# A change to a kernel

A Trainium2 kernel in Tile. Each change is traced through the code before it is run; then its result is given, and at the end why.

## The inputs

From the reference program:

~~~python
kernel_name = 'mk_prb_d1_jaxref_r2_11a9bf'
_drawn_inputs = setup_inputs
def setup_inputs(seed: int=0):
    np.random.seed(seed)
    _w = jnp.asarray
    def _L0_attn_setup():
        import jax, jax.numpy as jnp
        import numpy as np
        B, S, E = (2, 1024, 512)
        H, W_SIZE = (16, 128)
        D = E // H
        key = jax.random.key(seed)
        ks = jax.random.split(key, 7)
        std = 1.0 / np.sqrt(E)
        return {'x': jax.random.normal(ks[0], (B, S, E), dtype=jnp.float32), 'Wq': jax.random.normal(ks[1], (E, E), dtype=jnp.float32) * std, 'bq': jax.random.normal(ks[2], (E,), dtype=jnp.float32) * std, 'Wk': jax.random.normal(ks[3], (E, E), dtype=jnp.float32) * std, 'bk': jax.random.normal(ks[4], (E,), dtype=jnp.float32) * std, 'Wv': jax.random.normal(ks[5], (E, E), dtype=jnp.float32) * std, 'bv': jax.random.normal(ks[6], (E,), dtype=jnp.float32) * std}
    _L0_attn_in = _L0_attn_setup()
    def _L0_ffn_setup():
        import math
        import jax, jax.numpy as jnp
        import numpy as np
        CAPACITY_FACTOR = 1.25
        key = jax.random.key(seed)
        ks = jax.random.split(key, 5)
        B, S, H, F, E = (4, 2048, 512, 512, 32)
        scale_in = 1.0 / math.sqrt(H)
        scale_mid = 1.0 / math.sqrt(F)
        return {'x': jax.random.normal(ks[0], (B, S, H), dtype=jnp.float32), 'w_router': jax.random.normal(ks[1], (H, E), dtype=jnp.float32) * scale_in, 'w_gate': jax.random.normal(ks[2], (E, H, F), dtype=jnp.float32) * scale_in, 'w_up': jax.random.normal(ks[3], (E, H, F), dtype=jnp.float32) * scale_in, 'w_down': jax.random.normal(ks[4], (E, F, H), dtype=jnp.float32) * scale_mid}
    _L0_ffn_in = _L0_ffn_setup()
    _d = {'L0_attn_x': _L0_attn_in['x'], 'L0_attn_Wq': _L0_attn_in['Wq'], 'L0_attn_bq': _L0_attn_in['bq'], 'L0_attn_Wk': _L0_attn_in['Wk'], 'L0_attn_bk': _L0_attn_in['bk'], 'L0_attn_Wv': _L0_attn_in['Wv'], 'L0_attn_bv': _L0_attn_in['bv'], 'L0_ffn_w_router': _L0_ffn_in['w_router'], 'L0_ffn_w_gate': _L0_ffn_in['w_gate'], 'L0_ffn_w_up': _L0_ffn_in['w_up'], 'L0_ffn_w_down': _L0_ffn_in['w_down']}
    _x0 = _d['L0_attn_x']
    _d['L0_attn_x'] = jax.random.normal(jax.random.fold_in(jax.random.key(seed), 1), (8, 1024, 512), dtype=_x0.dtype)
    del _x0
    return _d
def setup_inputs(seed=0):
    import zlib
    import numpy as np
    out = dict(_drawn_inputs(seed))
    spreads = {}
    factors = {'L0_attn_Wq': 2.833, 'L0_attn_bq': 8.0, 'L0_attn_bk': 8.0, 'L0_attn_bv': 8.0}
    for name, (base, spread) in spreads.items():
        noise = np.random.default_rng([zlib.crc32(name.encode()), seed]).standard_normal(out[name].shape)
        drawn = base * np.exp(spread * noise) if base else spread * noise
        out[name] = jnp.asarray(drawn.astype(out[name].dtype))
    for name, factor in factors.items():
        out[name] = (out[name] * factor).astype(out[name].dtype)
    return out
~~~

## The kernel

This version passes the check below.

~~~python
from contextlib import ExitStack
import concourse.bass as bass
import concourse.tile as tile
from concourse import mybir
from concourse.masks import make_identity
from concourse._compat import with_exitstack
F32 = mybir.dt.float32
F32R = mybir.dt.float32r
I32 = mybir.dt.int32
AF = mybir.ActivationFunctionType
ALU = mybir.AluOpType
AX = mybir.AxisListType
PSUM = bass.MemoryType.PSUM
DRAM = bass.MemoryType.DRAM
P = 128
D = 32
LN_EPS = 1e-5
STEP, STEP1 = 5200.0, 7500.0
FAR = float(1 << 22)
@with_exitstack
def kernel_body(
    ctx: ExitStack,
    tc: tile.TileContext,
    x: bass.AP,
    wqkv: list,
    bqk: bass.AP,
    bv: bass.AP,
    w_router: bass.AP,
    w_gate: bass.AP,
    w_up: bass.AP,
    w_down: bass.AP,
    out: bass.AP,
    B: int,
):
    nc = tc.nc
    T, E = x.shape
    S = T // B
    NE = w_router.shape[1]
    FF = w_gate.shape[2]
    NT = S // P
    KC = E // P
    FC = FF // P
    NCK = E // D
    TPB = P // NCK
    U = 512
    NU = T // U
    PU = U // P
    HS = NT // 2
    C = -(-5 * T // (4 * NE))
    QN = -(-C // P)
    QROWS = [min(P, C - q * P) for q in range(QN)]
    ROWS = P * NE * QN
    scale = D ** -0.5
    const = ctx.enter_context(tc.tile_pool(name="const", bufs=1))
    dram = ctx.enter_context(tc.tile_pool(name="dram", bufs=1, space=DRAM))
    xn_d = dram.tile([T, E], F32, name="xn_d")
    tab_d = dram.tile([ROWS, 2], I32, name="tab_d")
    ident = const.tile([P, P], F32, name="ident")
    make_identity(nc, ident)
    ones = const.tile([P, P], F32, name="ones")
    nc.gpsimd.memset(ones, 1.0)
    eps = const.tile([P, 1], F32, name="eps")
    nc.gpsimd.memset(eps, LN_EPS)
    mask = const.tile([P, 3 * P], F32, name="mask")
    nc.gpsimd.memset(mask, 1.0)
    nc.gpsimd.affine_select(
        out=mask[:, 0:P], in_=mask[:, 0:P], pattern=[[1, P]], compare_op=ALU.is_ge,
        fill=0.0, base=0, channel_multiplier=-1,
    )
    nc.gpsimd.affine_select(
        out=mask[:, 2 * P :], in_=mask[:, 2 * P :], pattern=[[-1, P]], compare_op=ALU.is_gt,
        fill=0.0, base=0, channel_multiplier=1,
    )
    tri = mask[:, 0:P]
    eid = const.tile([P, NE], F32, name="eid")
    nc.gpsimd.iota(
        eid, pattern=[[1, NE]], base=-NE, channel_multiplier=0, allow_small_or_imprecise_dtypes=True
    )
    pair = const.tile([P, B * NT, 2], I32, name="pair")
    pair_f = pair.bitcast(F32)
    nc.gpsimd.iota(pair[:, :, 0], pattern=[[P, B * NT]], base=0, channel_multiplier=1)
    row_i = const.tile([P, B * NT], I32, name="row_i")
    count = const.tile([P, NE], F32, name="count")
    nc.gpsimd.memset(count, 0.0)
    far_keys = const.tile([P, HS, 2, 2], F32, name="far_keys")
    nc.gpsimd.memset(far_keys, float(S - 3 * P - 1))
    nc.gpsimd.memset(far_keys[:, 0, :, 0], float(S - 2 * P - 1))
    nc.gpsimd.memset(far_keys[:, HS - 1, :, 1], float(S - 2 * P - 1))
    tab = const.tile([P, NE * QN, 2], I32, name="tab")
    nc.gpsimd.memset(tab, 0)
    nc.gpsimd.iota(tab[:, :, 0], pattern=[[1, NE * QN]], base=T, channel_multiplier=NE * QN)
    tab_rows = tab_d.rearrange("(p r) c -> p r c", p=P)
    def load_raw(pool, w, name):
        t = pool.tile([P, KC, E], F32, tag="raw", name=f"raw_{name}")
        nc.sync.dma_start(out=t, in_=w.rearrange("(k p) f -> p k f", p=P))
        return t
    def split(pool, tag, name, raw):
        hi = pool.tile([P, KC, E], F32R, tag=f"{tag}h", name=f"{name}_h")
        lo = pool.tile([P, KC, E], F32R, tag=f"{tag}l", name=f"{name}_l")
        for h in range(2):
            ks = slice(h * KC // 2, (h + 1) * KC // 2)
            nc.scalar.copy(hi[:, ks], raw[:, ks])
            nc.vector.tensor_sub(lo[:, ks], raw[:, ks], hi[:, ks].bitcast(F32))
        return hi, lo
    with ExitStack() as ph:
        wp = ph.enter_context(tc.tile_pool(name="wqkv", bufs=1))
        xp = ph.enter_context(tc.tile_pool(name="xp", bufs=2))
        xtp = ph.enter_context(tc.tile_pool(name="xtp", bufs=1))
        stg = ph.enter_context(tc.tile_pool(name="stg", bufs=2))
        stk = ph.enter_context(tc.tile_pool(name="stk", bufs=2))
        vp = ph.enter_context(tc.tile_pool(name="vp", bufs=2))
        prob = ph.enter_context(tc.tile_pool(name="prob", bufs=2))
        ptp = ph.enter_context(tc.tile_pool(name="ptp", bufs=1))
        rout = ph.enter_context(tc.tile_pool(name="rout", bufs=1))
        small = ph.enter_context(tc.tile_pool(name="small", bufs=3))
        ps_s = ph.enter_context(tc.tile_pool(name="ps_s", bufs=3, space=PSUM))
        ps_t = ph.enter_context(tc.tile_pool(name="ps_t", bufs=2, space=PSUM))
        ps_o = ph.enter_context(tc.tile_pool(name="ps_o", bufs=1, space=PSUM))
        ps_m = ph.enter_context(tc.tile_pool(name="ps_m", bufs=2, space=PSUM))
        waiting = []
        turn = [0]
        def later(fn, turns):
            waiting.append((turn[0] + turns, fn))
        def tick():
            turn[0] += 1
            for item in [w for w in waiting if w[0] <= turn[0]]:
                waiting.remove(item)
                item[1]()
        mv_of = {}
        def stats(b, tiles):
            if b not in mv_of:
                mv_of[b] = small.tile([P, NT, 2], F32, tag="mv", name=f"mv_{b}", bufs=2)
            for t in tiles:
                xt = xp.tile([P, E], F32, tag="x", name=f"xs_{b}_{t}")
                nc.sync.dma_start(out=xt, in_=x[b * S + t * P : b * S + (t + 1) * P, :])
                yield
                st = small.tile([P, 6], F32, tag="st", name=f"st_{b}_{t}")
                nc.vector.bn_stats(st, xt)
                nc.vector.bn_aggr(mv_of[b][:, t, :], st)
                yield
            ts = slice(tiles[0], tiles[-1] + 1)
            nc.scalar.activation(mv_of[b][:, ts, 1], mv_of[b][:, ts, 1], AF.Sqrt, bias=eps)
            nc.vector.reciprocal(mv_of[b][:, ts, 1], mv_of[b][:, ts, 1])
            yield
        def norm(b, tiles):
            mv = mv_of[b]
            for t in tiles:
                rows = slice(b * S + t * P, b * S + (t + 1) * P)
                xt = xp.tile([P, E], F32, tag="x", name=f"xl_{b}_{t}")
                nc.sync.dma_start(out=xt, in_=x[rows, :])
                yield
                xn = xp.tile([P, E], F32, tag="xn", name=f"xn_{b}_{t}")
                nc.vector.tensor_scalar(
                    xn, xt, mv[:, t, 0:1], mv[:, t, 1:2], ALU.subtract, ALU.mult
                )
                nc.gpsimd.tensor_add(xt, xt, xn)
                yield
                nc.sync.dma_start(out=xn_d[rows, :], in_=xn)
                nc.sync.dma_start(out=out[rows, :], in_=xt)
                yield
        def layer_norm(b, tiles):
            yield from stats(b, tiles)
            yield from norm(b, tiles)
        TR, MM = 109, 216
        w_sb = []
        routes = []
        lg_of = {}
        qk_of, v_of = {}, {}
        def project(u):
            b, n0 = u * U // S, u * U % S // P
            xh = xtp.tile([P, KC, U], F32R, tag="xh", name=f"xh_{u}")
            xl = xtp.tile([P, KC, U], F32R, tag="xl", name=f"xl_{u}")
            def load_xn(t):
                xn = xp.tile([P, E], F32, tag="xr", name=f"xr_{u}_{t}")
                nc.sync.dma_start(out=xn, in_=xn_d[u * U + t * P : u * U + (t + 1) * P, :])
                xns.append(xn)
            xns = []
            for t in range(2):
                load_xn(t)
            yield 0
            for t in range(PU):
                xn = xns[t]
                pt = ps_m.tile([P, KC, P], F32, tag="m", name=f"ptx_{u}_{t}")
                for k in range(KC):
                    nc.tensor.transpose(pt[:, k, :], xn[:, k * P : (k + 1) * P], ident)
                ts = slice(t * P, (t + 1) * P)
                nc.scalar.copy(xh[:, :, ts], pt)
                nc.vector.tensor_sub(xl[:, :, ts], pt, xh[:, :, ts].bitcast(F32))
                if t + 2 < PU:
                    load_xn(t + 2)
                yield KC * TR
            qk_of[u] = []
            for i in range(2):
                qk_d = dram.tile([2, E, U], F32, name=f"qk_{u}_{i}")
                qk_of[u].append(qk_d)
                wh, wl = w_sb[i]
                for cb in range(KC):
                    fs = slice(cb * P, (cb + 1) * P)
                    pm = ps_m.tile([P, U], F32, tag="m", name=f"pm_{u}_{i}_{cb}")
                    for k in range(KC):
                        for j, (l, r) in enumerate(((wh, xh), (wh, xl), (wl, xh))):
                            nc.tensor.matmul(
                                pm, l[:, k, fs], r[:, k, :],
                                start=(k == 0 and j == 0), stop=(k == KC - 1 and j == 2),
                            )
                        if k == KC - 1:
                            st = stg.tile([P, 2, U], F32R, tag="st", name=f"st_{u}_{i}_{cb}")
                            bias = bqk_sb[:, i, cb : cb + 1]
                            nc.scalar.activation(st[:, 0], pm, AF.Identity, bias=bias)
                            nc.vector.scalar_tensor_tensor(
                                st[:, 1], pm, bias, st[:, 0].bitcast(F32), ALU.add, ALU.subtract
                            )
                            later(lambda o=qk_d[:, fs, :].rearrange("h p t -> p h t"), s=st.bitcast(F32):
                                  nc.sync.dma_start(out=o, in_=s), 2)
                        yield 3 * MM
            wh, wl = w_sb[2]
            v_d = dram.tile([U, E], F32, name=f"v_{u}")
            v_of[u] = v_d
            for t in range(PU):
                ts = slice(t * P, (t + 1) * P)
                pm = ps_m.tile([P, E], F32, tag="m", name=f"pv_{u}_{t}")
                for k in range(KC):
                    for j, (l, r) in enumerate(((xh, wh), (xh, wl), (xl, wh))):
                        nc.tensor.matmul(
                            pm, l[:, k, ts], r[:, k, :],
                            start=(k == 0 and j == 0), stop=(k == KC - 1 and j == 2),
                        )
                    if k == KC - 1:
                        vs = stg.tile([P, E], F32, tag="vs", name=f"vs_{u}_{t}", bufs=1)
                        nc.vector.tensor_tensor(vs, pm, bv_sb, ALU.add)
                        later(lambda o=v_d[ts, :], s=vs: nc.sync.dma_start(out=o, in_=s), 2)
                    yield 3 * MM
            if b not in lg_of:
                lg_of[b] = rout.tile([P, NT, NE], F32, tag="lg", name=f"lg_{b}", bufs=2)
            pl = ps_m.tile([2 * NE, U], F32, tag="m", name=f"pl_{u}")
            for k in range(KC):
                for j, r in enumerate((xh, xl)):
                    nc.tensor.matmul(
                        pl, wr_sb[:, k, :], r[:, k, :],
                        start=(k == 0 and j == 0), stop=(k == KC - 1 and j == 1),
                    )
                if k % 2:
                    yield 4 * MM
            lt = stg.tile([2 * NE, U], F32, tag="vs", name=f"lt_{u}", bufs=1)
            nc.scalar.copy(lt, pl)
            yield 0
            pg = ps_m.tile([P, PU, 2, NE], F32, tag="m", name=f"pg_{u}")
            for t in range(PU):
                nc.tensor.transpose(
                    pg[:, t].rearrange("p h e -> p (h e)"), lt[:, t * P : (t + 1) * P],
                    ident[: 2 * NE, : 2 * NE],
                )
            lg = lg_of[b][:, n0 : n0 + PU, :]
            nc.scalar.copy(lg, pg[:, :, 1, :])
            nc.vector.tensor_tensor(lg, lg, pg[:, :, 0, :], ALU.add)
            yield PU * TR
            if n0 + PU == NT:
                routes.append(route(b))
        def route(b):
            lg = lg_of.pop(b)
            def wide(v):
                return v.unsqueeze(2).to_broadcast([P, NT, NE])
            red = small.tile([P, NT], F32, tag="red", name=f"red_{b}")
            nc.vector.tensor_reduce(red, lg, AX.X, ALU.max)
            pr = rout.tile([P, NT, NE], F32, tag="pr", name=f"pr_{b}")
            nc.vector.tensor_tensor(pr, lg, wide(red), ALU.subtract)
            yield
            nc.scalar.activation(pr, pr, AF.Exp)
            yield
            nc.vector.tensor_reduce(red, pr, AX.X, ALU.add)
            nc.vector.reciprocal(red, red)
            nc.vector.tensor_tensor(pr, pr, wide(red), ALU.mult)
            gate = small.tile([P, NT], F32, tag="gate", name=f"gate_{b}")
            nc.vector.tensor_reduce(gate, pr, AX.X, ALU.max)
            cols = slice(b * NT, (b + 1) * NT)
            nc.gpsimd.tensor_copy(pair_f[:, cols, 1], gate)
            hot = rout.tile([P, NT, NE], F32, tag="hot", name=f"hot_{b}")
            eids = eid.unsqueeze(1).to_broadcast([P, NT, NE])
            nc.vector.tensor_tensor(hot, pr, wide(gate), ALU.is_equal)
            yield
            nc.vector.tensor_tensor(hot, hot, eids, ALU.mult)
            top = small.tile([P, NT], F32, tag="top", name=f"top_{b}")
            nc.vector.tensor_reduce(top, hot, AX.X, ALU.min)
            nc.vector.tensor_tensor(hot, eids, wide(top), ALU.is_equal)
            yield
            before = rout.tile([P, NT, NE], F32, tag="before", name=f"before_{b}")
            nc.gpsimd.tensor_copy(before[:, 0, :], count)
            for t in range(1, NT):
                nc.gpsimd.tensor_add(before[:, t, :], before[:, t - 1, :], hot[:, t - 1, :])
            nc.gpsimd.tensor_add(count, before[:, NT - 1, :], hot[:, NT - 1, :])
            yield
            yield
            ps = ps_m.tile([P, NT, NE], F32, tag="m", name=f"pos_{b}")
            psf = ps.rearrange("p t e -> p (t e)")
            nc.tensor.matmul(psf, tri, hot.rearrange("p t e -> p (t e)"), start=True, stop=False)
            nc.tensor.matmul(psf, ones, before.rearrange("p t e -> p (t e)"), start=False, stop=True)
            nc.vector.tensor_tensor(hot, hot, ps, ALU.mult)
            pos = small.tile([P, NT], F32, tag="pos", name=f"pos_{b}")
            nc.vector.tensor_reduce(pos, hot, AX.X, ALU.add)
            yield
            nq = NE * QN
            row = small.tile([P, NT], F32, tag="row", name=f"row_{b}")
            nc.vector.tensor_scalar(row, top, float(QN), float(NE * QN - nq), ALU.mult, ALU.add)
            nc.vector.scalar_tensor_tensor(row, pos, float(nq), row, ALU.mult, ALU.add)
            far = small.tile([P, NT], F32, tag="far", name=f"far_{b}")
            for q in range(1, QN):
                nc.vector.tensor_scalar(
                    far, pos, q * P + 0.5, float(1 - P * nq), ALU.is_gt, ALU.mult
                )
                nc.vector.tensor_add(row, row, far)
            nc.vector.tensor_scalar(far, pos, C + 0.5, FAR, ALU.is_gt, ALU.mult)
            nc.vector.tensor_add(row, row, far)
            nc.vector.tensor_copy(row_i[:, cols], row)
            yield
            for t in range(b * NT, (b + 1) * NT):
                nc.gpsimd.indirect_dma_start(
                    out=tab_d[:, :],
                    out_offset=bass.IndirectOffsetOnAxis(ap=row_i[:, t : t + 1], axis=0),
                    in_=pair[:, t, :],
                    in_offset=None,
                    bounds_check=ROWS - 1,
                    oob_is_err=False,
                )
                yield
        class Pair:
            pass
        def g_of(s, g):
            h, t = g // 2, g % 2 * HS + s
            return h, t, max(t - 1, 0), min(t + 2, NT)
        def fetch(n):
            u, t = n // PU, n % PU
            pr = Pair()
            pr.n = n
            pr.raw = []
            for i, parts in enumerate(((0, 0, 1), (0, 1, 0))):
                raw = stk.tile([3 * D, NCK, P], F32, tag="raw", name=f"raw_{n}_{i}")
                src = qk_of[u][i][:, :, t * P : (t + 1) * P].rearrange("h (c d) t -> h d c t", d=D)
                for s, part in enumerate(parts):
                    nc.sync.dma_start(out=raw[s * D : (s + 1) * D], in_=src[part])
                pr.raw.append(raw)
            pr.v = vp.tile([P, 2 * NT, D], F32, tag="v", name=f"v_{n}", bufs=3)
            nc.sync.dma_start(
                out=pr.v,
                in_=v_of[u][t * P : (t + 1) * P, :].rearrange(
                    "(hb ti) (c d) -> (ti c) hb d", ti=TPB, d=D
                ),
            )
            return pr
        def relay(pr, piece):
            i, h = piece % 2, piece // 2
            if h == 0:
                o = stk.tile([3 * D, 2 * NT, P], F32R, tag=f"qk{i}", name=f"qk_{pr.n}_{i}")
                pr.qk.append(o)
            src = pr.raw[i].rearrange("p c (hb ti) -> p hb ti c", ti=TPB)
            dst = pr.qk[i].rearrange("p hb (ti c) -> p hb ti c", ti=TPB)
            hs = slice(h * NT, (h + 1) * NT)
            nc.vector.tensor_copy(dst[:, hs], src[:, hs])
        def far_values(pr):
            v4 = pr.v.rearrange("p (h t) d -> p t h d", h=2)
            rest = vp.tile([P, HS, 2, 2, D], F32, tag="rest", name=f"rest_{pr.n}", bufs=1)
            def r(t):
                return rest[:, t % HS, :, t // HS, :]
            add = nc.gpsimd.tensor_add
            nc.gpsimd.tensor_copy(r(NT - 3), v4[:, NT - 1])
            for t in range(NT - 4, -1, -1):
                add(r(t), r(t + 1), v4[:, t + 2])
            nc.gpsimd.tensor_copy(r(NT - 2), v4[:, 0])
            for t in range(2, NT - 2):
                add(r(t), r(t), r(NT - 2))
                add(r(NT - 2), r(NT - 2), v4[:, t - 1])
            add(r(NT - 1), r(NT - 2), v4[:, NT - 3])
            pr.rest = rest
        def far_sums(pr):
            ps = ps_m.tile([P, HS * 4 * D], F32, tag="m", name=f"psr_{pr.n}")
            nc.tensor.matmul(
                ps, ones, pr.rest.rearrange("p s h f d -> p (s h f d)"), start=True, stop=True
            )
            pr.rs = vp.tile([P, HS * 4, D], F32, tag="rs", name=f"rs_{pr.n}")
            nc.scalar.copy(pr.rs, ps.rearrange("p (a d) -> p a d", d=D))
        W3 = 3 * P
        def scores(pr, s, g):
            h, t, j0, j1 = g_of(s, g)
            w = (j1 - j0) * P
            if g == 0:
                pr.p[s] = prob.tile([P, 4, W3 + 1], F32, tag="p", name=f"p_{pr.n}_{s}", bufs=3)
                nc.gpsimd.memset(pr.p[s][:, :, W3 : W3 + 1], 0.0)
                pr.mx[s] = small.tile([P, 4], F32, tag="mx", name=f"mx_{pr.n}_{s}")
            ps = ps_s.tile([P, W3], F32, tag="s", name=f"s_{pr.n}_{s}_{g}")
            nc.tensor.matmul(
                ps[:, :w], pr.qk[0][:, h * NT + t, :], pr.qk[1][:, h * NT + j0 : h * NT + j1, :],
                start=True, stop=True,
            )
            m0 = (j0 - t + 1) * P
            nc.vector.tensor_tensor_reduce(
                pr.p[s][:, g, W3 - w : W3], ps[:, :w], mask[:, m0 : m0 + w],
                scale=scale, scalar=0.0, op0=ALU.mult, op1=ALU.max,
                accum_out=pr.mx[s][:, g : g + 1],
            )
            if g == 3:
                nm = small.tile([P, 4], F32, tag="nm", name=f"nm_{pr.n}_{s}")
                nc.vector.tensor_scalar_mul(nm, pr.mx[s], -1.0)
                pr.nm[s] = nm
        def exps(pr, s, g):
            _, _, j0, j1 = g_of(s, g)
            w = (j1 - j0) * P
            pg = pr.p[s][:, g, W3 - w : W3 + 1]
            nc.scalar.activation(
                pg, pg, AF.Exp, bias=pr.nm[s][:, g : g + 1], accum_out=pr.den[:, s * 4 + g : s * 4 + g + 1]
            )
            if g == 3:
                nc.gpsimd.tensor_copy(pr.em[:, s * 4 : s * 4 + 4], pr.p[s][:, :, W3])
        PTN = [2, 3, 3, 2, 1]
        def roles(s):
            yield -1, (s - 1 if s else HS), (2 if s > 1 else s), (range(4) if s else (1, 3))
            yield 0, s, (0, 1, 1, 1)[s], range(4)
            yield 1, s + 1, 0, (range(4) if s < HS - 1 else (0, 2))
        def transposed(pr, s, r):
            dj, k, place, gs = list(roles(s))[r]
            if pr.pT is None:
                pr.pT = [
                    ptp.tile([P, 4, n * P], F32, tag=f"pT{i}", name=f"pT_{pr.n}_{i}")
                    for i, n in enumerate(PTN)
                ]
            pt = ps_t.tile([P, 4, P], F32, tag="t", name=f"t_{pr.n}_{s}_{r}")
            for g in gs:
                _, t, j0, j1 = g_of(s, g)
                c = W3 - (j1 - t - dj) * P
                nc.tensor.transpose(pt[:, g, :], pr.p[s][:, g, c : c + P], ident)
            g0, gd = gs[0], gs[1] - gs[0]
            o = pr.pT[k][:, g0::gd, place * P : (place + 1) * P]
            if r == 1:
                nc.vector.tensor_copy(o, pt[:, g0::gd, :])
            else:
                nc.scalar.copy(o, pt[:, g0::gd, :])
        def values(pr, k):
            if pr.o is None:
                pr.o = ps_o.tile([P, HS * P], F32, tag="o", name=f"o_{pr.n}")
            n = PTN[k]
            for g in range(4):
                h, half = g // 2, g % 2
                j = k + half * HS if k < HS else HS - half
                q0 = max(k - 1, 0) if k < HS else (HS - 1) * (1 - half)
                nc.tensor.matmul(
                    pr.o[g * D : (g + 1) * D, q0 * P : (q0 + n) * P],
                    pr.v[:, h * NT + j, :], pr.pT[k][:, g, :],
                    start=(k == 0), stop=(k == HS), skip_group_check=True,
                    tile_position=(0, g * D),
                )
        def finish_a(pr):
            pr.oT = vp.tile([P, HS * P], F32, tag="oT", name=f"oT_{pr.n}", bufs=1)
            nc.scalar.copy(pr.oT, pr.o)
            den = pr.den
            ef = small.tile([P, HS * 4], F32, tag="ef", name=f"ef_{pr.n}")
            nc.gpsimd.tensor_tensor(ef, pr.em, far_keys.rearrange("p s h f -> p (s h f)"), ALU.mult)
            nc.gpsimd.tensor_add(den, den, ef)
            pr.rd = small.tile([P, HS * 4], F32, tag="rd", name=f"rd_{pr.n}")
            nc.vector.reciprocal(pr.rd, den)
            wide = [P, HS * 4, D]
            nc.gpsimd.tensor_tensor(pr.rs, pr.rs, pr.em.unsqueeze(2).to_broadcast(wide), ALU.mult)
        def finish_b(pr):
            ps = ps_m.tile([P, HS * 4, D], F32, tag="m", name=f"av_{pr.n}")
            for s in range(HS):
                nc.tensor.transpose(
                    ps[:, s * 4 : s * 4 + 4, :].rearrange("p g d -> p (g d)"),
                    pr.oT[:, s * P : (s + 1) * P], ident,
                )
            wide = [P, HS * 4, D]
            nc.vector.tensor_tensor(pr.rs, ps, pr.rs, ALU.add)
            nc.gpsimd.tensor_tensor(pr.rs, pr.rs, pr.rd.unsqueeze(2).to_broadcast(wide), ALU.mult)
            o = pr.rs.rearrange("p (a f) d -> p a f d", f=2)
            bs = pr.base.rearrange("p (f s) (h d) -> p f (s h) d", f=2, d=D)
            for f in range(2):
                nc.gpsimd.tensor_add(bs[:, f], bs[:, f], o[:, :, f, :])
            later(lambda o=pr.rows, s=pr.base: nc.sync.dma_start(out=o, in_=s), 6)
        def load_base(pr):
            n = pr.n
            b, hp = n // NT, n % NT
            pr.rows = out[b * S : (b + 1) * S, hp * 2 * D : (hp + 1) * 2 * D].rearrange(
                "(t p) d -> p t d", p=P
            )
            pr.base = vp.tile([P, NT, 2 * D], F32, tag="base", name=f"base_{n}", bufs=2)
            nc.sync.dma_start(out=pr.base, in_=pr.rows)
        first = layer_norm(0, range(PU))
        for _ in range(5):
            next(first)
        raws = []
        for i, w in enumerate(wqkv[:2]):
            raws.append(load_raw(stk, w, i))
        for _ in first:
            pass
        bqk_sb = const.tile([P, 2, KC], F32, name="bqk_sb")
        nc.sync.dma_start(out=bqk_sb, in_=bqk)
        bv_sb = const.tile([P, E], F32, name="bv_sb")
        nc.sync.dma_start(out=bv_sb, in_=bv.unsqueeze(0).to_broadcast([P, E]))
        wr_raw = rout.tile([P, KC, NE], F32, tag="pr", name="wr_raw")
        nc.sync.dma_start(out=wr_raw, in_=w_router.rearrange("(k p) e -> p k e", p=P))
        nc.sync.dma_start(out=tab_rows, in_=tab)
        for i in range(2):
            w_sb.append(split(wp, f"w{i}", f"w{i}", raws[i]))
        w_sb.append(split(wp, "w2", "w2", load_raw(stk, wqkv[2], 2)))
        wr_sb = const.tile([P, KC, 2 * NE], F32R, name="wr_sb")
        nc.vector.tensor_copy(wr_sb[:, :, :NE], wr_raw)
        nc.vector.tensor_sub(wr_sb[:, :, NE:], wr_raw, wr_sb[:, :, :NE].bitcast(F32))
        rest_ln = layer_norm(0, range(PU, NT))
        for _ in project(0):
            tick()
            next(rest_ln, None)
        for _ in rest_ln:
            tick()
        for _ in range(4):
            tick()
        NPR = NU * PU
        steps = [(n, s) for n in range(NPR) for s in range(HS)]
        pairs = {}
        done = [0]
        def projects():
            for u in range(1, NU):
                while normed[0] < (u + 1) * U // P:
                    next(norms)
                yield from project(u)
                done[0] = u
        def all_norms():
            for b in range(1, B):
                for _ in stats(b, range(NT)):
                    yield
                for t in range(NT):
                    yield from norm(b, [t])
                    normed[0] += 1
        normed = [NT]
        norms = all_norms()
        fill = projects()
        clock = [0.0, 0.0]
        def work(ns):
            clock[0] += ns
        def pace(ns):
            clock[1] += ns
            while clock[0] < clock[1]:
                ns = next(fill, None)
                if ns is None:
                    clock[0] = clock[1]
                else:
                    clock[0] += ns
                tick()
        def begin(n):
            if n < NPR:
                while done[0] < n // PU:
                    clock[0] += next(fill)
                    tick()
                    if done[0] == n // PU:
                        for _ in range(4):
                            tick()
                pr = pairs[n] = fetch(n)
                pr.p, pr.mx, pr.nm = {}, {}, {}
                pr.pT = pr.o = None
                pr.qk = []
                pr.den = small.tile([P, HS * 4], F32, tag="den", name=f"den_{n}")
                pr.em = small.tile([P, HS * 4], F32, tag="em", name=f"em_{n}")
        def relays(n, pieces):
            if n < NPR:
                for i in pieces:
                    relay(pairs[n], i)
        def at(i):
            return pairs[steps[i][0]], steps[i][1]
        def scores_at(i, gs):
            if i < len(steps):
                for g in gs:
                    scores(*at(i), g)
                    work(163)
        def exps_at(i, gs):
            if i < len(steps):
                for g in gs:
                    exps(*at(i), g)
        ordered = ctx.enter_context(ExitStack())
        ordered.enter_context(tc.manual_schedule())
        last = len(steps) - 1
        def values_at(i):
            for lag, sv, ks in ((1, 3, (2, 4)), (2, 3, (3,)), (1, 1, (0,)), (1, 2, (1,))):
                if 0 <= i - lag <= last and steps[i - lag][1] == sv:
                    pv, _ = at(i - lag)
                    for k in ks:
                        values(pv, k)
                        work(PTN[k] * 260)
                    if ks == (3,):
                        finish_a(pv)
        begin(0)
        relays(0, range(4))
        begin(1)
        relays(1, range(1))
        for i in range(2):
            scores_at(i, range(4))
        exps_at(0, range(4))
        for i in range(len(steps) + 5):
            n, s = steps[min(i, last)]
            live = i <= last
            quarter = STEP / 4 if i > 10 else STEP1 / 4
            if live:
                if s == 0:
                    relays(n + 1, (1,))
                    far_values(pairs[n])
                if s == 1:
                    relays(n + 1, (2, 3))
                    far_sums(pairs[n])
                    work(860)
                if s == 2:
                    begin(n + 2)
                    load_base(pairs[n])
                if s == 3:
                    relays(n + 2, (0,))
                for _ in range(1 if i > 10 else 4):
                    next(norms, None)
                if s % 2 and routes:
                    if next(routes[0], 0) == 0:
                        routes.pop(0)
                scores_at(i + 2, (0, 1))
                pace(quarter)
                values_at(i)
                pr, _ = at(i)
                transposed(pr, s, 0)
                work(4 * TR)
                exps_at(i + 1, (0, 1))
                scores_at(i + 2, (2,))
                pace(quarter)
                transposed(pr, s, 1)
                work(4 * TR)
                scores_at(i + 2, (3,))
                if i % 3 == 0:
                    next(norms, None)
                pace(quarter)
                transposed(pr, s, 2)
                work(4 * TR)
                exps_at(i + 1, (2, 3))
            if live:
                pace(quarter)
            else:
                values_at(i)
                tick()
            if 0 <= i - 3 <= last and steps[i - 3][1] == HS - 1:
                finish_b(pairs.pop(steps[i - 3][0]))
                work(4 * TR)
        for r in routes:
            for _ in r:
                tick()
        for _ in range(8):
            tick()
        ordered.close()
    with ExitStack() as ph:
        wsp = ph.enter_context(tc.tile_pool(name="wsp", bufs=2))
        gat = ph.enter_context(tc.tile_pool(name="gat", bufs=2))
        act = ph.enter_context(tc.tile_pool(name="act", bufs=2))
        ps_x = ph.enter_context(tc.tile_pool(name="ps_x", bufs=2, space=PSUM))
        ps_h = ph.enter_context(tc.tile_pool(name="ps_h", bufs=2, space=PSUM))
        ps_y = ph.enter_context(tc.tile_pool(name="ps_y", bufs=2, space=PSUM))
        slots = act.tile([P, NE * QN, 2], I32, tag="slots", name="slots", bufs=1)
        nc.sync.dma_start(out=slots, in_=tab_rows)
        gates = slots.bitcast(F32)
        near = act.tile([P, NE * QN], I32, tag="near", name="near", bufs=1)
        nc.vector.tensor_scalar_min(near, slots[:, :, 0], float(T - 1))
        def gather(e):
            tiles = []
            for name, src in (("xg", xn_d), ("bs", out)):
                t = gat.tile([P, QN, E], F32, tag=name, name=f"{name}_{e}")
                for q, n in enumerate(QROWS):
                    s = e * QN + q
                    nc.gpsimd.indirect_dma_start(
                        out=t[:n, q, :],
                        out_offset=None,
                        in_=src[:, :],
                        in_offset=bass.IndirectOffsetOnAxis(ap=near[:n, s : s + 1], axis=0),
                        bounds_check=T - 1,
                        oob_is_err=False,
                    )
                tiles.append(t)
            return tiles
        def inputs(e, xg):
            xh = act.tile([P, KC, C], F32R, tag="xh", name=f"exh_{e}")
            xl = act.tile([P, KC, C], F32R, tag="xl", name=f"exl_{e}")
            for k in range(KC):
                pt = ps_x.tile([P, C], F32, tag="x", name=f"px_{e}_{k}")
                for q, n in enumerate(QROWS):
                    nc.tensor.transpose(
                        pt[:, q * P : q * P + n], xg[:n, q, k * P : (k + 1) * P], ident[:n, :n]
                    )
                nc.scalar.copy(xh[:, k, :], pt)
                nc.vector.tensor_sub(xl[:, k, :], pt, xh[:, k, :].bitcast(F32))
            return xh, xl
        srcs = [(e, i) for e in range(NE) for i in range(3)]
        ws = (w_gate, w_up, w_down)
        raw_of, w_of = {}, {}
        def load_w(m):
            if m < len(srcs):
                e, i = srcs[m]
                raw_of[m] = load_raw(wsp, ws[i][e], f"e{e}_{i}")
        def split_w(m):
            if m < len(srcs):
                e, i = srcs[m]
                w_of[m] = split(wsp, f"ew{i}", f"ew{e}_{i}", raw_of.pop(m))
        got = {0: gather(0)}
        for m in range(3):
            load_w(m)
            split_w(m)
        load_w(3)
        load_w(4)
        xT = {0: inputs(0, got[0][0])}
        got[1] = gather(1)
        for e in range(NE):
            xh, xl = xT.pop(e)
            bs = got.pop(e)[1]
            wg, wu, wd = (w_of.pop(e * 3 + i) for i in range(3))
            hh = act.tile([P, FC, C], F32R, tag="hh", name=f"hh_{e}")
            hl = act.tile([P, FC, C], F32R, tag="hl", name=f"hl_{e}")
            for f in range(FC):
                fs = slice(f * P, (f + 1) * P)
                pgu = []
                for name, (wh, wl) in (("g", wg), ("u", wu)):
                    ps = ps_h.tile([P, C], F32, tag=name, name=f"p{name}_{e}_{f}")
                    for k in range(KC):
                        for j, (l, r) in enumerate(((wh, xh), (wh, xl), (wl, xh))):
                            nc.tensor.matmul(
                                ps, l[:, k, fs], r[:, k, :],
                                start=(k == 0 and j == 0), stop=(k == KC - 1 and j == 2),
                            )
                    pgu.append(ps)
                sg = act.tile([P, C], F32, tag="sg", name=f"sg_{e}_{f}")
                nc.scalar.activation(sg, pgu[0], AF.Silu)
                nc.vector.tensor_tensor(sg, pgu[1], sg, ALU.mult)
                nc.scalar.copy(hh[:, f, :], sg)
                nc.vector.tensor_sub(hl[:, f, :], sg, hh[:, f, :].bitcast(F32))
                if f < 3:
                    m = e * 3 + 3 + f
                    split_w(m)
                    load_w(m + 2)
            if e + 1 < NE:
                xT[e + 1] = inputs(e + 1, got[e + 1][0])
            for q, n in enumerate(QROWS):
                s = e * QN + q
                py = ps_y.tile([P, E], F32, tag="y", name=f"py_{e}_{q}")
                for f in range(FC):
                    for j, (l, r) in enumerate(((hh, wd[0]), (hh, wd[1]), (hl, wd[0]))):
                        nc.tensor.matmul(
                            py[:n, :], l[:, f, q * P : q * P + n], r[:, f, :],
                            start=(f == 0 and j == 0), stop=(f == FC - 1 and j == 2),
                        )
                yo = act.tile([P, E], F32, tag="yo", name=f"yo_{e}_{q}", bufs=QN)
                nc.vector.scalar_tensor_tensor(
                    yo[:n, :], py[:n, :], gates[:n, s, 1:2], bs[:n, q, :], ALU.mult, ALU.add
                )
                nc.gpsimd.indirect_dma_start(
                    out=out[:, :],
                    out_offset=bass.IndirectOffsetOnAxis(ap=slots[:n, s, 0:1], axis=0),
                    in_=yo[:n, :],
                    in_offset=None,
                    bounds_check=T - 1,
                    oob_is_err=False,
                )
            if e + 2 < NE:
                got[e + 2] = gather(e + 2)
def kernel(**inputs):
    import numpy as np
    import concourse.bacc as bacc
    from concourse.bass_utils import run_bass_kernel_spmd
    def given(name):
        return np.asarray(inputs["L0_" + name])
    def by_chunk(v):
        return v.reshape(-1, P).T
    x = given("attn_x")
    B, S, E = x.shape
    arrays = {
        "x": x.reshape(B * S, E),
        "wq": given("attn_Wq").T,
        "wk": given("attn_Wk").T,
        "wv": given("attn_Wv").T,
        "bqk": np.stack([by_chunk(given(f"attn_b{n}")) for n in "qk"], axis=1),
        "bv": given("attn_bv"),
        "w_router": given("ffn_w_router"),
        "w_gate": given("ffn_w_gate"),
        "w_up": given("ffn_w_up"),
        "w_down": given("ffn_w_down"),
    }
    arrays = {f"in_{n}_dram": np.ascontiguousarray(a) for n, a in arrays.items()}
    nc = bacc.Bacc("TRN2", target_bir_lowering=False, num_devices=1)
    args = [
        nc.dram_tensor(n, a.shape, mybir.dt.from_np(a.dtype), kind="ExternalInput").ap()
        for n, a in arrays.items()
    ]
    out = nc.dram_tensor("out_0_dram", (B * S, E), F32, kind="ExternalOutput").ap()
    with tile.TileContext(nc) as tc:
        kernel_body(
            tc, args[0], args[1:4], *args[4:], out, B
        )
    r = run_bass_kernel_spmd(nc, [arrays], core_ids=[0])
    return r.results[0]["out_0_dram"].reshape(B, S, E)
~~~

## The check

Each version is built for the chip and then run in the instruction-level simulator with its race detector on. The run must end, and the outputs must be finite and agree with the reference within bounds. A version can fail by a data race, a semaphore race, a deadlock, NaN or inf, wrong values, a read of memory that it has not written, or a refusal by the build. The simulator fills memory that was never written with NaN and refuses most reads of bytes that still belong to an earlier tile. Tile gives a tile its slot at its first write; tiles of one tag take their slots in the order in which the code first writes them, while other ready work may be reordered; a deadlock over slots is found when the kernel is built. The race detector takes semaphore waits and drains, with what follows from them, as order. Queue order serves between TensorE's matmuls and transposes, except in the row-tile case below; on another engine it does not order a compute instruction's write after an earlier compute instruction's read, whatever the distance. It also counts as data races, when nothing orders them, two engines on one PSUM bank and 32-partition quadrant, reads included; two matmuls from different row tiles of one tiling mode into one bank and quadrant; and two Pool instructions in which different Q7 cores both read or both write the same 16 partitions, the cores being counted from each operand's start partition. A wait on an engine's compute instruction covers its earlier compute instructions. Most reads of SBUF or PSUM bytes last written under another tensor's name are refused, padding included.

## Change 1, to the kernel above

~~~diff
--- before.py
+++ after.py
@@ -83,9 +83,9 @@
     count = const.tile([P, NE], F32, name="count")
     nc.gpsimd.memset(count, 0.0)
     far_keys = const.tile([P, HS, 2, 2], F32, name="far_keys")
-    nc.gpsimd.memset(far_keys, float(S - 3 * P - 1))
-    nc.gpsimd.memset(far_keys[:, 0, :, 0], float(S - 2 * P - 1))
-    nc.gpsimd.memset(far_keys[:, HS - 1, :, 1], float(S - 2 * P - 1))
+    nc.gpsimd.memset(far_keys, float(S - 3 * P))
+    nc.gpsimd.memset(far_keys[:, 0, :, 0], float(S - 2 * P))
+    nc.gpsimd.memset(far_keys[:, HS - 1, :, 1], float(S - 2 * P))
     tab = const.tile([P, NE * QN, 2], I32, name="tab")
     nc.gpsimd.memset(tab, 0)
     nc.gpsimd.iota(tab[:, :, 0], pattern=[[1, NE * QN]], base=T, channel_multiplier=NE * QN)
@@ -184,11 +184,24 @@
                 for k in range(KC):
                     nc.tensor.transpose(pt[:, k, :], xn[:, k * P : (k + 1) * P], ident)
                 ts = slice(t * P, (t + 1) * P)
-                nc.scalar.copy(xh[:, :, ts], pt)
+                nc.vector.tensor_copy(xh[:, :, ts], pt)
                 nc.vector.tensor_sub(xl[:, :, ts], pt, xh[:, :, ts].bitcast(F32))
                 if t + 2 < PU:
                     load_xn(t + 2)
-                yield KC * TR
+                yield 3 * MM * 2
+            if b not in lg_of:
+                lg_of[b] = rout.tile([P, NT, NE], F32, tag="lg", name=f"lg_{b}", bufs=2)
+            pl = ps_m.tile([2 * NE, U], F32, tag="m", name=f"pl_{u}")
+            for k in range(KC):
+                for j, r in enumerate((xh, xl)):
+                    nc.tensor.matmul(
+                        pl, wr_sb[:, k, :], r[:, k, :],
+                        start=(k == 0 and j == 0), stop=(k == KC - 1 and j == 1),
+                    )
+                if k % 2:
+                    yield 4 * MM
+            lt = stg.tile([2 * NE, U], F32, tag="vs", name=f"lt_{u}", bufs=1)
+            nc.scalar.copy(lt, pl)
             qk_of[u] = []
             for i in range(2):
                 qk_d = dram.tile([2, E, U], F32, name=f"qk_{u}_{i}")
@@ -206,13 +219,23 @@
                         if k == KC - 1:
                             st = stg.tile([P, 2, U], F32R, tag="st", name=f"st_{u}_{i}_{cb}")
                             bias = bqk_sb[:, i, cb : cb + 1]
-                            nc.scalar.activation(st[:, 0], pm, AF.Identity, bias=bias)
+                            nc.vector.tensor_scalar_add(st[:, 0], pm, bias)
                             nc.vector.scalar_tensor_tensor(
                                 st[:, 1], pm, bias, st[:, 0].bitcast(F32), ALU.add, ALU.subtract
                             )
                             later(lambda o=qk_d[:, fs, :].rearrange("h p t -> p h t"), s=st.bitcast(F32):
                                   nc.sync.dma_start(out=o, in_=s), 2)
                         yield 3 * MM
+            pg = ps_m.tile([P, PU, 2, NE], F32, tag="m", name=f"pg_{u}")
+            for t in range(PU):
+                nc.tensor.transpose(
+                    pg[:, t].rearrange("p h e -> p (h e)"), lt[:, t * P : (t + 1) * P],
+                    ident[: 2 * NE, : 2 * NE],
+                )
+            lg = lg_of[b][:, n0 : n0 + PU, :]
+            nc.scalar.copy(lg, pg[:, :, 1, :])
+            nc.vector.tensor_tensor(lg, lg, pg[:, :, 0, :], ALU.add)
+            yield 3 * MM
             wh, wl = w_sb[2]
             v_d = dram.tile([U, E], F32, name=f"v_{u}")
             v_of[u] = v_d
@@ -230,30 +253,6 @@
                         nc.vector.tensor_tensor(vs, pm, bv_sb, ALU.add)
                         later(lambda o=v_d[ts, :], s=vs: nc.sync.dma_start(out=o, in_=s), 2)
                     yield 3 * MM
-            if b not in lg_of:
-                lg_of[b] = rout.tile([P, NT, NE], F32, tag="lg", name=f"lg_{b}", bufs=2)
-            pl = ps_m.tile([2 * NE, U], F32, tag="m", name=f"pl_{u}")
-            for k in range(KC):
-                for j, r in enumerate((xh, xl)):
-                    nc.tensor.matmul(
-                        pl, wr_sb[:, k, :], r[:, k, :],
-                        start=(k == 0 and j == 0), stop=(k == KC - 1 and j == 1),
-                    )
-                if k % 2:
-                    yield 4 * MM
-            lt = stg.tile([2 * NE, U], F32, tag="vs", name=f"lt_{u}", bufs=1)
-            nc.scalar.copy(lt, pl)
-            yield 0
-            pg = ps_m.tile([P, PU, 2, NE], F32, tag="m", name=f"pg_{u}")
-            for t in range(PU):
-                nc.tensor.transpose(
-                    pg[:, t].rearrange("p h e -> p (h e)"), lt[:, t * P : (t + 1) * P],
-                    ident[: 2 * NE, : 2 * NE],
-                )
-            lg = lg_of[b][:, n0 : n0 + PU, :]
-            nc.scalar.copy(lg, pg[:, :, 1, :])
-            nc.vector.tensor_tensor(lg, lg, pg[:, :, 0, :], ALU.add)
-            yield PU * TR
             if n0 + PU == NT:
                 routes.append(route(b))
         def route(b):
@@ -382,8 +381,7 @@
             h, t, j0, j1 = g_of(s, g)
             w = (j1 - j0) * P
             if g == 0:
-                pr.p[s] = prob.tile([P, 4, W3 + 1], F32, tag="p", name=f"p_{pr.n}_{s}", bufs=3)
-                nc.gpsimd.memset(pr.p[s][:, :, W3 : W3 + 1], 0.0)
+                pr.p[s] = prob.tile([P, 4, W3], F32, tag="p", name=f"p_{pr.n}_{s}", bufs=3)
                 pr.mx[s] = small.tile([P, 4], F32, tag="mx", name=f"mx_{pr.n}_{s}")
             ps = ps_s.tile([P, W3], F32, tag="s", name=f"s_{pr.n}_{s}_{g}")
             nc.tensor.matmul(
@@ -397,18 +395,13 @@
                 accum_out=pr.mx[s][:, g : g + 1],
             )
             if g == 3:
-                nm = small.tile([P, 4], F32, tag="nm", name=f"nm_{pr.n}_{s}")
-                nc.vector.tensor_scalar_mul(nm, pr.mx[s], -1.0)
-                pr.nm[s] = nm
+                nc.vector.tensor_scalar_mul(pr.nm[:, s * 4 : s * 4 + 4], pr.mx[s], -1.0)
         def exps(pr, s, g):
             _, _, j0, j1 = g_of(s, g)
             w = (j1 - j0) * P
-            pg = pr.p[s][:, g, W3 - w : W3 + 1]
-            nc.scalar.activation(
-                pg, pg, AF.Exp, bias=pr.nm[s][:, g : g + 1], accum_out=pr.den[:, s * 4 + g : s * 4 + g + 1]
-            )
-            if g == 3:
-                nc.gpsimd.tensor_copy(pr.em[:, s * 4 : s * 4 + 4], pr.p[s][:, :, W3])
+            pg = pr.p[s][:, g, W3 - w : W3]
+            c = slice(s * 4 + g, s * 4 + g + 1)
+            nc.scalar.activation(pg, pg, AF.Exp, bias=pr.nm[:, c], accum_out=pr.den[:, c])
         PTN = [2, 3, 3, 2, 1]
         def roles(s):
             yield -1, (s - 1 if s else HS), (2 if s > 1 else s), (range(4) if s else (1, 3))
@@ -428,10 +421,7 @@
                 nc.tensor.transpose(pt[:, g, :], pr.p[s][:, g, c : c + P], ident)
             g0, gd = gs[0], gs[1] - gs[0]
             o = pr.pT[k][:, g0::gd, place * P : (place + 1) * P]
-            if r == 1:
-                nc.vector.tensor_copy(o, pt[:, g0::gd, :])
-            else:
-                nc.scalar.copy(o, pt[:, g0::gd, :])
+            nc.scalar.copy(o, pt[:, g0::gd, :])
         def values(pr, k):
             if pr.o is None:
                 pr.o = ps_o.tile([P, HS * P], F32, tag="o", name=f"o_{pr.n}")
@@ -449,6 +439,7 @@
         def finish_a(pr):
             pr.oT = vp.tile([P, HS * P], F32, tag="oT", name=f"oT_{pr.n}", bufs=1)
             nc.scalar.copy(pr.oT, pr.o)
+            nc.scalar.activation(pr.em, pr.nm, AF.Exp)
             den = pr.den
             ef = small.tile([P, HS * 4], F32, tag="ef", name=f"ef_{pr.n}")
             nc.gpsimd.tensor_tensor(ef, pr.em, far_keys.rearrange("p s h f -> p (s h f)"), ALU.mult)
@@ -534,6 +525,7 @@
             clock[0] += ns
         def pace(ns):
             clock[1] += ns
+            tick()
             while clock[0] < clock[1]:
                 ns = next(fill, None)
                 if ns is None:
@@ -544,16 +536,17 @@
         def begin(n):
             if n < NPR:
                 while done[0] < n // PU:
-                    clock[0] += next(fill)
+                    clock[0] += next(fill, 0)
                     tick()
                     if done[0] == n // PU:
                         for _ in range(4):
                             tick()
                 pr = pairs[n] = fetch(n)
-                pr.p, pr.mx, pr.nm = {}, {}, {}
+                pr.p, pr.mx = {}, {}
                 pr.pT = pr.o = None
                 pr.qk = []
                 pr.den = small.tile([P, HS * 4], F32, tag="den", name=f"den_{n}")
+                pr.nm = small.tile([P, HS * 4], F32, tag="nm", name=f"nm_{n}")
                 pr.em = small.tile([P, HS * 4], F32, tag="em", name=f"em_{n}")
         def relays(n, pieces):
             if n < NPR:
@@ -580,6 +573,9 @@
                     for k in ks:
                         values(pv, k)
                         work(PTN[k] * 260)
+                    if ks == (2, 4):
+                        far_sums(pv)
+                        work(860)
                     if ks == (3,):
                         finish_a(pv)
         begin(0)
@@ -596,14 +592,12 @@
             if live:
                 if s == 0:
                     relays(n + 1, (1,))
-                    far_values(pairs[n])
                 if s == 1:
                     relays(n + 1, (2, 3))
-                    far_sums(pairs[n])
-                    work(860)
                 if s == 2:
                     begin(n + 2)
                     load_base(pairs[n])
+                    far_values(pairs[n])
                 if s == 3:
                     relays(n + 2, (0,))
                 for _ in range(1 if i > 10 else 4):
~~~

### Trace

1. The hunks, in order.
- `far_keys`: constants rise by 1 (640, 768).
- `project`: the `xh` copy moves to VectorE, and its yield grows from 436 to 1296.
- `pl`/`lt` (tag "vs", bufs=1; ps_m tag "m") move before q/k.
- The `st[:, 0]` bias add moves to VectorE.
- `pg`/`lg` move between q/k and v; the old block goes.
- `p` loses column W3 and its memset; `nm` becomes one [P,16] tile per pair.
- `exps` loses the `em` copy; all `pT` copies go to ScalarE.
- `finish_a` computes `em = exp(nm)`.
- `pace` gains an unconditional `tick()`; `begin` uses `next(fill, 0)`.
- `far_sums` moves into `values_at`; `far_values` moves to s == 2.

2. Numbers: T=8192, NT=8, HS=4, PU=4, NU=16, NPR=64. Do the far counts still agree? Before, the zero column added exp(-mx) once to `den`, so the constants carried -1. Now `den` covers w columns only. An interior tile has 1024-384=640 far keys; the edge tiles (s=0, f=0 gives t=0; s=3, f=1 gives t=7) have 768. `exp(nm)` equals the old exp(0+nm). The arithmetic matches.

3. Is `nm` written before it is read? `scores_at(i+2,(3,))` writes columns s*4..s*4+3 in step i, and `exps_at(i+1,...)` for that same s runs in step i+1. `finish_a(n)` runs at step 4n+5 (lag 2, sv=3), after all 16 columns exist (last write at 4n+1). Slots: `nm_n` is first written at 4n-2 and freed at 4n+5; `nm_{n+1}` lives 4n+2..4n+9; `nm_{n+2}` starts at 4n+6. Three slots cover two live tiles. `em_n` is written in `finish_a` before both Pool reads there.

4. `rest` (bufs=1): written at 4n+2, read by `far_sums` at 4n+4, next written at 4n+6. `rs` (bufs=2): written 4n+4, last read in `finish_b` at 4n+6. `v_{n+2}` is loaded at 4n+2 while `v_n` and `v_{n+1}` are live, which fills bufs=3; `v_{n-1}` was last read at 4n+1. For n=63, the non-live branch calls `values_at(256)`, where step 255 has s=3, so `far_sums` still runs.

5. Does tag "vs" cycle? Order per project: `lt_u` is written, read by the `pg` transposes, then `vs_u_0..3`. Each `vs` store is `later(..., 2)`, and the next `vs` write comes four yields on, each followed by a tick. The last store is registered before the final yield; `lt_{u+1}` is written only after seven yields of the next project. The slot is freed in time.

6. Can `psr` starve tag "m" (2 slots)? An open `pm` or `pl` holds one slot across yields. `psr`, `av` and `pos` are each written and read within one uninterrupted block, so they pass through the other slot. `pl` is read by `nc.scalar.copy(lt, pl)` on the resume after its last yield. No cycle forms.

7. Operands. `tensor_copy(xh, pt)` and `tensor_scalar_add(st[:, 0], pm, bias)` each take one PSUM tensor and write float32r to SBUF; the bias is an SBUF fp32 [P,1] pointer scalar. The Trainium skill, PSUM — Partial Sum Buffer, permits one PSUM tensor input on VectorE and does not count pointer scalars. `wr_sb` is written before `project(0)` starts. Whether VectorE rounds float32r as ScalarE does, the Trainium skill does not say; the low part is formed from the bits actually stored, so hi+lo is kept.

8. The v projection is now the end of `project`. The last `later(... dma_start(out=v_d[ts], ...), 2)` is followed by one yield only; before, four more yields followed it. Is the store of rows 384..511 issued before `fetch` reads them? That read is pair 4u+3, fetched at step 16u+6. The store is issued two ticks after registration, and `pace` now ticks four times per step. For project 0, `for _ in range(4): tick()` flushes it. Rows 0..127 are read by pair 4u, so the flush matters for q/k and `v` t=0.

9. `begin(4u)` runs at step 16u-6 and loops until `done[0] == u`. `done[0] = u` is set on the resume after the last yield; the generator then enters project u+1 and yields 0, and four ticks follow. If `pace` finished the project earlier, `done` was set at least one resume after the last registration, so one tick has passed, and the tick after that resume makes two. All stores are issued before `fetch`. For u=15 the generator ends on that resume, which `next(fill, 0)` absorbs.

10. Does the `out` store precede its slot's reuse? `finish_b(n)` at the end of step 4n+6 registers the store of `base_n` with delay 6. `base` has bufs=2; `base_{n+1}` is loaded at 4n+6 and `base_{n+2}` at 4n+10. Steps 4n+7..4n+9 give at least 12 ticks. The store comes first. At the tail: `finish_b(63)` at i=258, then ticks at 259, 260 and eight more.

11. Pacing. A project now yields 5184+1728+20736+648+10368 = 38664, against 35012 before. Sixteen steps grant 16×5200 = 83200. Attention work per pair is 16×163 + 12×436 + 11×260 + 860 + 436 = 11996, so 47984 per 16 steps, leaving 35216. The projects fall behind, so `begin` forces each completion and `pace` then does no fill until the clock catches up. Previously ticks came only with fill; the new `tick()` keeps deferred stores moving in those gaps. Inside the forced loop every yield is followed by a tick.

12. Does forcing the generator disturb `norms`? `while normed[0] < (u+1)*U//P: next(norms)` runs norms ahead of any `load_xn`, so `xn_d` is stored first. On entering project u+1, two "xr" loads take slots freed by earlier transposes. `load_base` for batch b reads `out` rows of all eight tiles at step 32b+2; `begin(8b+4)` comes later, but project 2b finishing at 32b-6 enters project 2b+1, which demands `normed` ≥ 8(b+1).

13. `lg` (bufs=2) is now written earlier. `route(b)` is appended when project 2b+1 ends, by step 32b+10, and advances on odd s; its last read of `lg` precedes its first yield. `lg_{b+2}` is written in project 2b+4, after project 2b+3 ends, about 32 steps later. The slot is free. `route` needs 16 advances, 32 steps, one batch period, and the tail loop drains the rest.

14. PSUM readers: `pg` is read by ScalarE, then by VectorE, whose add reads `lg` and so waits on the copy. `pt` and `pm` now have VectorE as the only reader. The removed memset and Pool copy carried no order needed elsewhere: `p` is first written by `tensor_tensor_reduce`, and transposes read only columns from W3-w up. SBUF: each `p` tile shrinks 16 bytes a partition; each `nm` tile grows from 16 to 64 bytes.

15. No fault was found. The riskiest new access is the `v_d` store at the end of `project` against `fetch`, closed by the tick count and `if done[0] == n // PU: for _ in range(4): tick()`. A slot deadlock under the shifted pacing and a build refusal of `tensor_scalar_add` into float32r remain small risks. The forecast is a pass.

Verdict before the run: it passes the check (chance of passing: 75 in 100).

### Result

The version passed the check.

## Why change 1 passed

A near version deadlocked:

~~~text
DeadlockException: Deadlock detected!
Tile psr_6_3027 (needed by I-3028, InstMatmult from kernel.py::374) is waiting for a slot of tag 'm' of pool 'ps_m' (bufs=2); all of that tag's slots are held by pm_3_0_1_2951, pm_3_0_2_3014.
Tile base_6_2843 (needed by I-2844, InstDMACopy from kernel.py::473) is waiting for a slot of tag 'base' of pool 'vp' (bufs=2); all of that tag's slots are held by base_4_2217, base_5_2529.
If the tiles on a line above must be live at the same time, raise bufs= for their tag or give some of them another tag.
  line 779, in kernel: with tile.TileContext(nc) as tc:
~~~

From that version to this one:

~~~diff
--- before.py
+++ after.py
@@ -526,4 +526,5 @@
         def pace(ns):
             clock[1] += ns
+            tick()
             while clock[0] < clock[1]:
                 ns = next(fill, None)
~~~

The weakest place is tag "base" (bufs=2). `finish_b(n)` defers the store of `base_n` by `later(..., 6)` at the end of step 4n+6, and `load_base(n+2)` first writes `base_{n+2}` at step 4n+10. Both DMAs are on `nc.sync` inside `tc.manual_schedule()`. The deciding rule comes from the code and the message: six ticks must fall between the two, or the load waits for a slot that only a later-issued store frees.

The added `tick()` in `pace` guarantees 12 ticks in steps 4n+7..4n+9. Without it, `pace` ticks only inside its fill loop. By hand count (not run), fill stands at 78624 after step 22 and must reach 83736 by step 25. That takes three 1296 yields and two 864 yields, so five ticks. `done[0]` is already 2, so `begin(8)` adds none. `base_6` then precedes the store of `base_4`, matching "held by base_4_2217, base_5_2529".

The `psr_6` line is likely secondary: VectorE stalls on `xt` loads queued behind `base_6`, so `pm_3_0_1` is never read out. The original kernel was protected by shorter yields: ten 648 yields in that window (hand count). The deadlock arose at build, so nothing reached a chip; the simulator pass settles nothing about the chip.

The trace in hindsight. The forecast was right. Step 10 decided it: "at least 12 ticks" between the deferred `out` store and the load of `base_{n+2}`.

Step 11, "`begin` forces each completion", is false: by hand count `pace` finishes projects 1 to 3 (fill 118952 needed by step 41, against 115992). The near version's shortage came from the long 1296 and 864 yields, with no forced completion before it. Step 13, "needs 16 advances, 32 steps", is false: a 17th advance pops the route, so 34 steps. Step 8, "the flush matters for q/k and `v` t=0", is false: those stores are issued two ticks after registration, well before the project's last yield. Step 15 ranked the `v_d` store riskiest; the near run points to "base".

The result settles step 15's doubts on slots and `tensor_scalar_add`, for build and simulator only. On step 7 it shows that the outputs stay within bounds, not that VectorE rounds float32r as ScalarE does.

To carry over. When a change lengthens the yields that drive `tick()`, count the ticks between each `later(...)` store and the next first write into that tag's slot. Here fewer than six ticks put the load ahead of the store that frees its slot on the same queue.
